# A change to a kernel

A Trainium2 kernel in raw Bass. Each change is traced through the code before it is run; then its result is given, and at the end why.

## The inputs

From the reference program:

~~~python
kernel_name = 'mk_gps_d1_gnn_r8_dc9ed9'
~~~

The reference program's inputs, by name, type and shape:

~~~text
x: float32 [6250, 256]
src: int32 [100000]
dst: int32 [100000]
L0_gnn_W: float32 [256, 256]
L0_gnn_b: float32 [256]
L0_mix_wq: float32 [256, 256]
L0_mix_bq: float32 [256]
L0_mix_wk: float32 [256, 256]
L0_mix_bk: float32 [256]
L0_mix_wv: float32 [256, 256]
L0_mix_bv: float32 [256]
L0_mix_wo: float32 [256, 256]
L0_mix_bo: float32 [256]
L0_ffn_gate_w: float32 [256, 8]
L0_ffn_gate_b: float32 [8]
L0_ffn_w1: float32 [8, 256, 1024]
L0_ffn_b1: float32 [8, 1024]
L0_ffn_w2: float32 [8, 1024, 256]
L0_ffn_b2: float32 [8, 256]
~~~

## The kernel

This version passes the check below. Parts that the changes do not touch are left out, as marked.

~~~python
from contextlib import ExitStack
import concourse.bass as bass
from concourse import mybir
F32 = mybir.dt.float32
F16 = mybir.dt.float16
I32 = mybir.dt.int32
ALU = mybir.AluOpType
ACT = mybir.ActivationFunctionType
AX = mybir.AxisListType.X
P = 128
D = 256
DK = D // P
# ... lines 13 to 17 left out
N = 6250
NT = -(-N // P)
# ... lines 20 to 34 left out
EBLK = -(-ECP // P)
# ... lines 36 to 40 left out
NX = 8
F = 1024
FC = F // P
# ... lines 44 to 49 stand in the diff
RB = 6
RING_X = -(-(RQ - FIRST) * G * D // DX) - 1
# ... lines 52 to 56 left out
T0 = 8
LEAD = 3
END = NT + BEHIND
J0 = END - T0
PLANNED = J0 + LEAD
JB = 4
FB = 4
PB = 8
GW = D + NX
BIG = 1.0e6
EPS = 1e-5
PAD_DST = 100000.0
MAGIC = 1.5 * 2.0 ** 23
# ... lines 70 to 76 stand in the diff
    w1_v = w1.rearrange("e (k p) f -> (e k) p f", p=P)
    with ExitStack() as ctx:
        def sb(name, shape, dt=F32):
            return ctx.enter_context(nc.sbuf_tensor(name, shape, dt))
# ... lines 81 to 99 left out
        iota_row = upper_of(P)
# ... lines 101 to 120 left out
        jrow = part_of(JB * ROW).rearrange("p (a d) -> p a d", a=JB)
# ... lines 122 to 126 left out
        fin = part_of(FB * D).rearrange("p (a d) -> p a d", a=FB)
        b2r = part_of(D)
# ... lines 129 to 147 left out
        gcon = sb("gcon", [P, 2, NX])
        xgs = sb("xgs", [P, NT, NX])
        std = sb("std", [P, NT])
        bqs = sb("bqs", [P, DK])
        gbs = sb("gbs", [P, NX])
# ... lines 153 to 157 left out
        expert_m8 = sb("expert_m8", [P, NX])
# ... lines 159 to 163 left out
        chunk_id = sb("chunk_id", [P, EBLK])
        chunk_i = sb("chunk_i", [P, EBLK], I32)
        lohi = sb("lohi", [NT, 2])
        new_col = sb("new_col", [NT, 1])
        spans = sb("spans", [1, 2, 64], I32)
        words = spans[0:1, 0, :]
# ... lines 170 to 176 stand in the diff
        sel_f = onehot[:, :, :, :].rearrange("p a b c -> p (a b c)").bitcast(F32)
        tile_iota = sb("tile_iota", [P, P])
        mv = sel_f[:, 0:2 * NT].rearrange("p (t a) -> p t a", a=2)
        rstd = sel_f[:, 2 * NT:3 * NT]
        iota_i = tile_iota[:, :].bitcast(I32)
# ... lines 182 to 184 left out
        rows_sb = sb("rows_sb", [P, RB, ROW])
        empty = rows_sb[:, 0, :]
        row_at = sb("row_at", [P, RB], I32)
        jtok = sb("jtok", [P, FB], I32)
        lg = sb("lg", [P, 5, NX])
# ... lines 190 to 204 stand in the diff
        pQ = bank("pQ")
        pH0 = bank("pH0")
        pH1 = bank("pH1")
        pY = bank("pY")
        pX = bank("pX")
        names = """w_in wg_ok w_late w_more w_big consts iota_ok ident_ok e_src e_dst e_padded e_f32 e_ps e_copied e_bound e_bt e_lohi
          e_rowps e_row e_newps e_new e_baseps spans_ok idx_ok x_pad zeroed tab_st rows_z ln_stats ln_std ln_rs ln_xn ln_xv
          xt_ps xt_sb ln_hi ln_dif ln_lo gw_wide gw_sb gc_in gc_ps gc_ok k_ps kb_ok ke_ok kk_ok kv_used gs_ok gt_ps gt_ok
# ... lines 213 to 219 stand in the diff
        x_in = [sem(f"x_in{i}") for i in range(BATCHES)]
        block = ctx.enter_context(nc.Block())
        class Chain:
            def __init__(self, eng, s, at=0):
                self.eng, self.s, self.n, self.at = eng, s, 0, at
            def __call__(self, ins):
                ins.then_inc(self.s, 1)
                self.n += 1
                self.eng.wait_ge(self.s, self.at + self.n)
            def mark(self, ins):
                ins.then_inc(self.s, 1)
                self.n += 1
            def wait(self):
                self.eng.wait_ge(self.s, self.at + self.n)
        def hold(eng, name):
            eng.sem_inc(S[name], 1)
# ... lines 236 to 241 left out
        def keys_ps(t):
            return (pT, pQ, pX, pY)[t % KB][:, 0:GW]
        def normed(eng, t):
            i, j = t // NB, t % NB
            if j < HALF_B:
                eng.wait_ge(S["ln_xn"], i * HALF_B + j + 1)
# ... lines 248 to 255 stand in the diff
                t0, n = i * NB, len(batch_tiles(i))
# ... lines 257 to 276 left out
            sp.dma_start(wks[:, :, D:GW], gate_w.rearrange("(k p) n -> p k n", p=P)).then_inc(S["w_late"], 16)
# ... lines 278 to 284 left out
            with nc.allow_non_contiguous_dma(reason="bias columns"):
# ... lines 286 to 288 left out
            sp.dma_start(bvs[0:1, :], bv.rearrange("(a n) -> a n", a=1)).then_inc(S["w_more"], 16)
# ... lines 290 to 296 stand in the diff
            sp.dma_start(xres, x_t[0, :, :]).then_inc(S["xr_in"], 16)
            def load_res(t, last=False):
                sp.wait_ge(S["tb_ok"], t)
                hold(sp, "sp_hold")
                if last:
                    sp.dma_start(xres[0:LAST, :], x[(NT - 1) * P:N, :]).then_inc(S["xr_in"], 16)
                else:
                    sp.dma_start(xres, x_t[bass.ds(t, 1), :, :].rearrange("t p d -> p (t d)")).then_inc(S["xr_in"], 16)
            def store_x1(t, last=False):
                sp.wait_ge(S["x1_ok"], t + 1)
                hold(sp, "sp_hold")
                if last:
                    sp.dma_start(out[(NT - 1) * P:N, :], rows_sb[0:LAST, t % RB, 0:D]).then_inc(S["row_st"], 16)
                else:
                    sp.dma_start(out_t[bass.ds(t, 1), :, :].rearrange("t p d -> p (t d)"),
                                 rows_sb[:, bass.ds(t % RB, 1), 0:D].rearrange("p a d -> p (a d)")).then_inc(S["row_st"], 16)
# ... lines 313 to 315 left out
            def load_rows(j, scattered, first=False):
                sp.wait_ge(S["plan_ok"], j + 1)
                hold(sp, "sp_hold")
                tile = load_plan(sp, j, 0)
                sp.wait_ge(S["scat_done"], scattered)
# ... lines 321 to 326 left out
                sp.dma_start(jrow[:, bass.ds(j % JB, 1), :].rearrange("p a d -> p (a d)"),
                             rows_t[bass.ds(tile, 1), :, :].rearrange("t p d -> p (t d)")).then_inc(S["j_in"], 16)
            def load_weights(j, first=False):
                e = load_plan(sp, j, 1)
                for h, (used, name) in enumerate((("h0_ps", "w1a_in"), ("h1_ps", "w1b_in"))):
# ... lines 332 to 334 left out
                    sp.dma_start(w1b[:, h, :, :], w1_v[bass.ds(e * DK, DK), :, h * 512:h * 512 + 512].rearrange("k p f -> p k f")).then_inc(S[name], 16)
            def load_bias(j, first=False):
                e = load_plan(sp, j, 1)
                if not first:
                    sp.wait_ge(S["y_sb"], j)
                    hold(sp, "sp_hold")
                sp.dma_start(b2r, b2[bass.ds(e, 1), :].broadcast_to([P, D])).then_inc(S["b2_in"], 16)
            def load_out(e):
                sp.dma_start(w2s[:, bass.ds(e * FC * D, FC * D)].rearrange("p (c d) -> p c d", c=FC),
                             w2[bass.ds(e, 1), :, :].rearrange("e (c p) d -> p (e c) d", p=P)).then_inc(S["w_big"], 16)
            def step(t, rows=True, weights=True, bias=True, big=False):
                if not isinstance(t, int) or 1 <= t <= NT:
                    store_x1(t - 1, isinstance(t, int) and t == NT)
                if rows:
                    load_rows(t - T0 + 2, t * 16 - 16, rows == "first")
                if not isinstance(t, int) or t + 1 < NT:
                    load_res(t + 1, isinstance(t, int) and t + 1 == NT - 1)
                if weights:
                    load_weights(t - T0 + 1, weights == "first")
                if bias:
                    load_bias(t - T0, bias == "first")
                if big:
                    load_out(t)
                if not isinstance(t, int) or 1 <= t <= NT:
                    stored(t - 1)
# ... lines 360 to 375 left out
            end = sp.value_load(last_job, min_val=J0, max_val=J0 + NX * JOBS)
# ... lines 377 to 379 left out
            sp.wait_ge(S["fin_sc"], end * 16 + 32)
# ... lines 381 to 383 left out
        def _(g):
            g.memset(edges[:, 0:ESTG].bitcast(I32), int(PAD_DST)).then_inc(S["e_padded"], 1)
            g.memset(edges[:, ESTG:2 * ESTG].bitcast(I32), 0).then_inc(S["e_padded"], 1)
            g.memset(xall[:, NT - 1, 0:D], 0.0).then_inc(S["x_pad"], 1)
            g.iota(iota_i, [[1, P]], base=0, channel_multiplier=0).then_inc(S["iota_ok"], 1)
            g.iota(chunk_i[:, :], [[P, EBLK]], base=0, channel_multiplier=1).then_inc(S["iota_ok"], 1)
            g.memset(ident[:, :], 0.0).then_inc(S["consts"], 1)
            g.memset(tri[:, :], 1.0).then_inc(S["consts"], 1)
# ... lines 392 to 412 stand in the diff
                    g.tensor_scalar(xall[:, t, 0:D], xall[:, t, 0:D], mv[:, t, 0:1], rstd[:, t:t + 1],
                                    ALU.subtract, ALU.mult).then_inc(S["ln_xn"], 1)
# ... lines 415 to 423 left out
            def finish(j):
                g.wait_ge(S["fin_sc"], j * 16 + 16)
                g.sem_inc(S["fin_free"], 1)
                g.wait_ge(S["fin_ok"], j + 1)
                hold(g, "pool_hold")
                def send(b):
                    g.indirect_dma_start(out[:, :], bass.IndirectOffsetOnAxis(ap=jtok[:, b:b + 1], axis=0),
                                         fin[:, b, :], None,
                                         bounds_check=N - 1, oob_is_err=False).then_inc(S["fin_sc"], 16)
                pick((g.snap(j % FB), 0), FB, send)
            def event(t, done_r):
                g.wait_ge(S["scat_done"], t * 16 + 16)
                g.sem_inc(S["row_free"], 1)
                g.wait_ge(S["row_ok"], t + 1)
# ... lines 438 to 444 stand in the diff
                    g.reg_add(done_r, done_r, 1)
                    g.sem_inc(S["pool_hold"], 1)
            def load_end(reg, t):
                g.load(reg, words[0:1, bass.ds(t, 1)])
                w = g.snap(reg)
                g.reg_mov(reg, w // PACK + w % PACK)
                g.reg_add(reg, reg, -1)
            def events(tile, tend, done_r, f):
                with g.While(lambda: g.snap(tend) < f - LAG):
# ... lines 454 to 460 left out
            def copy_idx(i, half):
                o = half * HALF
                g.tensor_copy(idx[:, o:o + HALF], src_t[:, bass.ds((i % TURNS) * IDX + o, HALF)]).then_inc(S["idx_ok"], 1)
            def gather(i, q, tile=None, tend=None, done_r=None):
# ... lines 465 to 474 left out
                for j in range(G):
                    g.indirect_dma_start(gathered[:, s * G + j, :], None, table[:, :],
                                         bass.IndirectOffsetOnAxis(ap=idx[:, q * G + j:q * G + j + 1], axis=0)).then_inc(landed[s], 16)
# ... lines 478 to 502 left out
            end = g.value_load(last_job, min_val=J0, max_val=J0 + NX * JOBS)
            with g.Fori(NT - T0, end + 1) as j:
                finish(j)
        @block.scalar
        def _(a):
# ... lines 508 to 510 left out
            a.dma_start(w_last, gnn_w[DC:D, :].broadcast_to([P, D])).then_inc(S["w_in"], 16)
            a.dma_start(wos[:, :, 0:D], wo.rearrange("(k p) n -> p k n", p=P)).then_inc(S["w_in"], 16)
# ... lines 513 to 519 stand in the diff
                a.activation(std[:, t0:t0 + n], mv[:, t0:t0 + n, 1], ACT.Sqrt, bias=eps[:, 0:1]).then_inc(S["ln_std"], 1)
            def columns_out(t):
                a.wait_ge(S["xt_ps"], t + 1)
                a.activation(xts[:, t, :, :].rearrange("p k n -> p (k n)"), turned(t), ACT.Copy).then_inc(S["xt_sb"], 1)
            def high(t):
                normed(a, t)
                a.activation(tall[:, t, 0:DC], xall[:, t, 0:DC], ACT.Copy).then_inc(S["ln_hi"], 1)
            def low(t):
                a.wait_ge(S["ln_dif"], t + 1)
                a.activation(tall[:, t, D:D + DC], dif[:, t % NB, 0:DC], ACT.Copy, scale=LO).then_inc(S["ln_lo"], 1)
            std_(0)
            std_(1)
            for t in range(NT + 2):
# ... lines 533 to 540 left out
                if t == 3 * NB:
                    for w, b in enumerate((pH0, pH1)):
                        a.wait_ge(S["gw_wide"], w + 1)
                        a.activation(turned_w[:, w, :, :].rearrange("p k n -> p (k n)"), b[:, :], ACT.Copy).then_inc(S["gw_sb"], 1)
            def features(t, b):
                a.wait_ge(S["kb_ok"], t + 1)
                a.activation(kr[:, b, :], kb[:, b, :], ACT.Relu)
                a.activation(kb[:, b, :], kb[:, b, :], ACT.Exp).then_inc(S["ke_ok"], 1)
# ... lines 549 to 559 left out
            a.activation(ksr[0:1, :], pX[0:1, 0:D], ACT.Copy).then_inc(S["gt_ok"], 1)
            a.wait_ge(S["m_ps"], 1)
            for k in range(DK):
                a.activation(ms[:, k, :], (pQ, pT)[k][:, 0:GW], ACT.Copy).then_inc(S["ms_ok"], 1)
            def ready(t):
                a.wait_ge(S["rdeg_ok"], t + 1)
                a.sem_inc(S["act_hold"], 1)
                a.activation(ss, pA[:, 0:D], ACT.Copy, scale=rdeg[:, 0:1]).then_inc(S["ah_ok"], 1)
            def query(t, den=True):
                if isinstance(t, int) and t == 0:
                    a.wait_ge(S["qd_ps"], 1)
                else:
                    a.wait_ge(S["qf_ok"], t)
                    a.sem_inc(S["act_hold"], 1)
                    a.wait_ge(S["qd_ps"], t + 1)
                for out_, f in ((qr, ACT.Relu), (qe, ACT.Exp)):
                    for k in range(DK):
                        ins = a.activation(out_[:, k * P:(k + 1) * P], pQ[:, k * P:(k + 1) * P], f, bias=bqs[:, k:k + 1])
                ins.then_inc(S["qe_ok"], 1)
            def divisor(t):
                a.wait_ge(S["qd_ps"], t + 2)
                a.activation(qn, pQ[:, D:2 * D], ACT.Identity, bias=eps[:, 1:2]).then_inc(S["dn_ok"], 1)
            def deviation(t):
                a.wait_ge(S["st_ok"], t + 1)
# ... lines 584 to 596 stand in the diff
                a.activation(cols[:, lo:hi], pT[:, lo:hi], ACT.Copy).then_inc(S["t_sb"], 1)
            def hidden(j):
                e = load_plan(a, j, 1)
                for h, (name, ph) in enumerate((("h0_ps", pH0), ("h1_ps", pH1))):
                    a.wait_ge(S[name], j + 1)
                    for c in range(FC // 2):
# ... lines 603 to 609 stand in the diff
                if inner or t + 1 < NT:
                    query(t + 1)
                if inner or t < NT:
                    divisor(t)
                if turn:
# ... lines 615 to 631 stand in the diff
            a.wait_ge(S["tail_ok"], 1)
# ... lines 633 to 642 stand in the diff
            def turn_edges(a):
                pe.wait_ge(S["e_f32"], a + 1)
                for b in range(EBLK):
                    o = ((pT, pQ), (pX, pY))[a][b // 4][:, (b % 4) * P:(b % 4 + 1) * P]
                    ins = pe.transpose(o, edge_f(a)[:, b, :], ident[:, :])
                ins.then_inc(S["e_ps"], 1)
            def turn(t):
# ... lines 650 to 690 left out
            pe.matmul(pX[0:NT, 0:1], new_row[0:1, 0:NT], ident[0:1, 0:1], start=True, stop=True).then_inc(S["e_newps"], 1)
# ... lines 692 to 714 left out
            with pe.register("held") as at_r, pe.register("pair") as pair_r, pe.register("now") as now_r, pe.register("last") as last_r:
# ... lines 716 to 788 left out
                def expert(j):
                    e = load_plan(pe, j, 1)
                    if not isinstance(j, int) or j >= 1:
                        pe.wait_ge(S["y_sb"], j)
# ... lines 793 to 819 left out
                def step(t, turn=True, work=True, out_=True):
                    inner = not isinstance(t, int)
                    if inner or 1 <= t <= NT:
                        ins = project_sum(t - 1)
                    else:
                        pe.wait_ge(S["t_sb"], t)
                    if inner or 2 <= t:
                        ins = count(t - 2)
                    if inner or t >= 1:
                        ins.then_inc(S["px_ps"], 1)
                    if inner or t < NT:
                        pe.wait_ge(S["qf_ok"], t + 1)
                        pe.sem_inc(S["pe_hold"], 1)
                        if inner or t + 1 < NT:
                            query(t + 1)
                        divisor(t).then_inc(S["qd_ps"], 1)
                    if out_:
                        expert(t - T0 - 1)
                    if work:
                        hidden(t - T0)
                    if inner or t < NT:
                        ins = turn_sums(t)
                    if turn:
                        ins = turn_rows(t - T0 + 1)
                    ins.then_inc(S["t_ps"], 1)
                    if inner or t + 1 < NT:
                        sum_start(load_span(t + 1))
                        sum_rest()
# ... lines 848 to 908 left out
                end = pe.value_load(last_job, min_val=J0, max_val=J0 + NX * JOBS)
                expert(n + (J0 - 2))
                pe.wait_ge(S["t_sb"], end + (END - J0))
# ... lines 912 to 915 left out
        def _(v):
            c = Chain(v, S["dve_c"])
            v.wait_ge(S["iota_ok"], 2)
            c.mark(v.tensor_copy(iota_row[:, :], iota_i))
            c.mark(v.tensor_scalar(expert_m8[:, :], iota_i[:, 0:NX], float(-NX), None, ALU.add))
            c.mark(v.tensor_copy(chunk_id[:, :], chunk_i[:, :]))
            c.mark(v.memset(cnt16[:, :], 0.0))
            v.wait_ge(S["ident_ok"], 2)
# ... lines 924 to 932 stand in the diff
            def edge_limits():
# ... lines 934 to 942 stand in the diff
                b0, b1_ = ((pT, pQ), (pX, pY))[a]
# ... lines 944 to 949 left out
            def rest(t):
# ... lines 951 to 953 left out
                v.tensor_tensor(dif[:, t % NB, 0:DC], xall[:, t, 0:DC], tall[:, t, 0:DC], ALU.subtract).then_inc(S["ln_dif"], 1)
# ... lines 955 to 979 left out
            for i in range(BATCHES):
                t0, n = i * NB, len(batch_tiles(i))
                v.wait_ge(S["ln_std"], i + 1)
                v.reciprocal(rstd[:, t0:t0 + n], std[:, t0:t0 + n]).then_inc(S["ln_rs"], 1)
                v.wait_ge(S["ln_rs"], i + 1)
                for t in batch_tiles(i)[HALF_B:]:
                    v.tensor_scalar(xall[:, t, 0:D], xall[:, t, 0:D], mv[:, t, 0:1], rstd[:, t:t + 1],
                                    ALU.subtract, ALU.mult).then_inc(S["ln_xv"], 1)
# ... lines 988 to 1052 left out
            c(v.tensor_scalar(base_row[0:1, 0:NT], pT[0:1, 0:NT], float(EQ), None, ALU.mult))
            c.mark(v.tensor_tensor(new_row[0:1, 0:NT], lh_row[0:1, 1, 0:NT], lh_row[0:1, 0, 0:NT], ALU.subtract))
            c(v.tensor_tensor(lh_row[0:1, 0, 0:NT], lh_row[0:1, 0, 0:NT], base_row[0:1, 0:NT], ALU.add))
            c.mark(v.scalar_tensor_tensor(words[0:1, 0:NT], lh_row[0:1, 0, 0:NT], float(PACK), new_row[0:1, 0:NT], ALU.mult, ALU.add))
            c.mark(v.tensor_copy(ends[0:1, 0, :], lh_row[0:1, 0, 0:NT]))
            c.mark(v.tensor_tensor(ends[0:1, 2, :], lh_row[0:1, 0, 0:NT], new_row[0:1, 0:NT], ALU.add))
            c.mark(v.scalar_tensor_tensor(ends[0:1, 1, :], new_row[0:1, 0:NT], float(EARLY), lh_row[0:1, 0, 0:NT], ALU.min, ALU.add))
# ... lines 1060 to 1066 stand in the diff
                v.tensor_tensor(kb[:, b, :], keys_ps(t)[:, 0:D], bks, ALU.add).then_inc(S["kb_ok"], 1)
# ... lines 1068 to 1074 stand in the diff
                v.reg_mov(pair_r, 1)
                def one_hot(ch, wait=True):
                    n = v.snap(pair_r)
                    if wait:
                        v.wait_ge(S["oh_slots"], n)
                    v.tensor_tensor(onehot[:, n % OQ, :, :],
                                    tile_iota[:, :].rearrange("p (a n) -> p a n", a=1).broadcast_to([P, G, P]),
                                    dst_t[:, bass.ds(ch % EQ * G, G)].rearrange("p (g a) -> p g a", a=1).broadcast_to([P, G, P]),
                                    ALU.is_equal).then_inc(S["oh_ready"], 1)
# ... lines 1084 to 1089 left out
                def early():
                    one_hots(v.snap(first_r), v.snap(mid_r), wait=False)
                def some():
                    mid, end = v.snap(mid_r), v.snap(end_r)
                    with v.If(mid < end):
                        one_hot(mid)
                        v.reg_add(mid_r, mid_r, 1)
                        v.sem_inc(S["dve_hold"], 1)
                def late():
                    mid, end = v.snap(mid_r), v.snap(end_r)
                    with v.If(mid < end):
                        one_hots(mid, end)
                        v.sem_inc(S["dve_hold"], 1)
                def next_tile(t):
                    load_ends(t + 1)
                    v.wait_ge(S["oh_ready"], v.snap(pair_r))
                    v.sem_inc(S["dve_hold"], 1)
                    p = part("tile_c", t)
# ... lines 1108 to 1115 left out
                def shares(t):
# ... lines 1117 to 1123 left out
                    v.tensor_tensor(qn, qf, qn, ALU.mult).then_inc(S["qn_ok"], 1)
                def degrees(t):
# ... lines 1126 to 1131 left out
                    v.reciprocal(rdeg[:, :], deg[:, :]).then_inc(S["rdeg_ok"], 1)
                def combine(t):
                    v.wait_ge(S["ah_ok"], t + 1)
                    hold(v, "dve_hold")
                    v.scalar_tensor_tensor(ss, pA[:, D:2 * D], rdeg[:, 1:2], ss, ALU.mult, ALU.add).then_inc(S["s_ok"], 1)
# ... lines 1137 to 1140 left out
                def node_out(t):
                    k = part("x1_c", t)
                    v.wait_ge(S["tb_ok"], t + 1)
                    hold(v, "dve_hold")
                    v.wait_ge(S["row_stored"], t + 1)
                    hold(v, "dve_hold")
                    v.wait_ge(S["row_free"], t + 1)
                    hold(v, "dve_hold")
# ... lines 1149 to 1155 stand in the diff
                    assert k.n == K["x1_c"]
                    hold(v, "dve_hold")
                    v.bn_aggr(sc[:, 0:2], stats[:, 0, 0, :]).then_inc(S["st_ok"], 1)
                def route(t):
# ... lines 1160 to 1173 stand in the diff
                def place(t):
                    k = part("place_c", t)
                    v.wait_ge(S["oh_ok"], t + 1)
                    hold(v, "dve_hold")
                    v.wait_ge(S["ex_ok"], t + 1)
                    hold(v, "dve_hold")
                    k.mark(v.reciprocal(rows_sb[:, t % RB, C_PRB:C_PRB + 1], sc[:, 5:6]))
                    v.wait_ge(S["px_ps"], t + 2)
                    hold(v, "dve_hold")
# ... lines 1183 to 1230 stand in the diff
                    v.sem_inc(S["j_free"], 1)
                def step(t, planned=True, job=True):
                    inner = not isinstance(t, int)
                    if inner or t < NT:
                        late()
                        degrees(t)
                    if inner or t + 1 < NT:
                        next_tile(t)
                    if inner or t < NT:
                        combine(t)
                    if inner or 1 <= t <= NT:
                        node_out(t - 1)
                    if inner or t >= 2:
                        place(t - 2)
                    if planned:
                        plan(t - T0 + LEAD, 1.0 if isinstance(t, int) and t == END - 1 else float(P))
                    if inner or t >= 1:
                        v.sem_inc(S["px_free"], 1)
                    if inner or t < NT:
                        shares(t)
                    if inner or t + 1 < NT:
                        queries(t + 1)
                    if inner or t < NT:
                        residual(t)
                    if inner or 1 <= t <= NT:
                        route(t - 1)
                    if job:
                        post(t - T0 - 1)
# ... lines 1259 to 1286 left out
                v.wait_ge(S["ms_ok"], 2)
# ... lines 1288 to 1293 stand in the diff
                v.sem_inc(S["j_free"], JB)
                queries(0)
                some()
                step(0, False, False)
                step(1, False, False)
                with v.Fori(2, T0 - LEAD) as t:
                    step(t, False, False)
                with v.Fori(T0 - LEAD, T0 + 1) as t:
                    step(t, True, False)
                with v.Fori(T0 + 1, NT - 1) as t:
                    step(t)
# ... lines 1305 to 1311 stand in the diff
                c(v.tensor_reduce(sc[0:1, 0:1], lg[0:1, 0, :], AX, ALU.add))
                c.mark(v.tensor_scalar(tail_n, sc[0:1, 0:1], float(LEAD), None, ALU.add))
                c(v.tensor_scalar(last_job, sc[0:1, 0:1], float(J0 + LEAD - 1), None, ALU.add))
                v.sem_inc(S["tail_ok"], 1)
                n = v.value_load(tail_n, min_val=LEAD, max_val=NX * JOBS)
                plan(PLANNED, 1.0)
                plan(PLANNED + 1, 1.0)
                with v.Fori(0, n) as i:
                    post(i + (J0 - 1))
                    plan(i + (PLANNED + 2), 1.0)
                end = v.value_load(last_job, min_val=J0, max_val=J0 + NX * JOBS)
# ... lines 1323 to 1344 left out
~~~

## The check

Each version is built for the chip and then run in the instruction-level simulator with its race detector on. The run must end, and the outputs must be finite and agree with the reference within bounds. A version can fail by a data race, a semaphore race, a deadlock, NaN or inf, wrong values, a read of memory that it has not written, or a refusal by the build. The simulator fills memory that was never written with NaN and refuses most reads of bytes that still belong to an earlier tile.

## Change 1, to the kernel above

~~~diff
--- before.py
+++ after.py
@@ -44,6 +44,8 @@
 CAP = 977
 SLOTS = 1024
 JOBS = SLOTS // P
+ES = 16
+ROWS = NX * ES * P
 LO = 2048.0
 ROW = D + 4
 C_RSTD, C_NMR, C_PRB, C_TOK = D, D + 1, D + 2, D + 3
@@ -70,7 +72,7 @@
 def gps_block(nc, x, src, dst, gnn_w, gnn_b, wq, bq, wk, bk, wv, bv, wo, bo,
               gate_w, gate_b, w1, b1, w2, b2, out):
     table = nc.dram_tensor("table", [NT * P, 2 * D], F16).ap()
-    rows = nc.dram_tensor("rows", [NX * SLOTS + P, ROW], F32).ap()
+    rows = nc.dram_tensor("rows", [ROWS, ROW], F32).ap()
     rows_t = rows.rearrange("(s p) d -> s p d", p=P)
     x_t = x[0:(NT - 1) * P, :].rearrange("(t p) d -> t p d", p=P)
     out_t = out[0:(NT - 1) * P, :].rearrange("(t p) d -> t p d", p=P)
@@ -170,7 +172,7 @@
         rounds = spans[0:1, 1, 0:1]
         last_job = spans[0:1, 1, 1:2]
         tail_n = spans[0:1, 1, 2:3]
-        planw = sb("planw", [1, PB * 2], I32)
+        planw = sb("planw", [1, PB], I32)
         ends = sb("ends", [1, 3, NT], I32)
         idx = sb("idx", [P, IDX], I32)
         onehot = sb("onehot", [P, OQ, G, P], F16)
@@ -190,15 +192,13 @@
         sc = sb("sc", [P, 12])
         oh16 = sb("oh16", [P, NX], F16)
         cnt16 = sb("cnt16", [P, NX], F16)
-        rn = sb("rn", [P, 2])
         sd = sb("sd", [P, 1])
-        tok = sb("tok", [P, 1])
-        wts = sb("wts", [1, NX + 1])
-        pend = sb("pend", [1, NX + 1])
-        psel = sb("psel", [1, NX + 1])
-        pst = sb("pst", [1, 3, NX + 1])
-        ptmp = sb("ptmp", [1, 2, NX + 1])
-        pout = sb("pout", [1, 4])
+        tok_i = sb("tok_i", [P, NT], I32)
+        neg_inf = sb("neg_inf", [P, 1])
+        first_row = sb("first_row", [1, NX])
+        next_tile_ = sb("next_tile_", [1, NX])
+        pend = sb("pend", [1, 2, NX])
+        pout = sb("pout", [1, 1])
         pA = bank("pA")
         pD = bank("pD")
         pT = bank("pT")
@@ -213,7 +213,7 @@
           kvt_ps kvt_ok m_ps ms_ok bo_in slots relayed oh_slots oh_ready agg_done rdeg_ok ah_ok s_ok xr_in tb_ok
           qd_ps qe_ok qf_ok dn_ok qn_ok px_ps px_free t_ps t_sb x1_ok st_ok sd_ok nmx_ok ex_ok oh_ok row_ok row_st
           row_stored row_free scat_done plan_ok tail_ok w1a_in w1b_in b2_in j_in j_free xj_ok h0_ps h1_ps h_sb y_ps y_sb
-          fin_ok fin_sc fin_free dve_c tile_c agg_c share_c x1_c route_c place_c plan_c post_c sp_hold act_hold dve_hold
+          fin_ok fin_sc fin_free dve_c tile_c agg_c share_c x1_c route_c place_c plan_c post_c b2_ok sp_hold act_hold dve_hold
           pool_hold pe_hold""".split()
         S = {n: sem(n) for n in names}
         landed = [sem(f"landed{j}") for j in range(RQ)]
@@ -248,8 +248,8 @@
             else:
                 eng.wait_ge(S["ln_xv"], i * HALF_B + j - HALF_B + 1)
         def load_plan(eng, j, k):
-            top = NX * SLOTS // P if k == 0 else NX - 1
-            return eng.value_load(planw[0:1, bass.ds(j % PB * 2 + k, 1)], min_val=0, max_val=top)
+            tile = eng.value_load(planw[0:1, bass.ds(j % PB, 1)], min_val=0, max_val=(NX - 1) * ES + JOBS)
+            return tile if k == 0 else eng.snap(tile // ES)
         @block.sync
         def _(sp):
             def load_x(i):
@@ -290,7 +290,7 @@
             sp.dma_start(gbs[:, :], gate_b.partition_broadcast(P)).then_inc(S["w_more"], 16)
             sp.wait_ge(S["rows_z"], 2)
             for i in range(1, NX):
-                sp.dma_start(rows_t[i * JOBS:(i + 1) * JOBS, :, :].rearrange("s p d -> p s d"),
+                sp.dma_start(rows_t[i * ES + 1:i * ES + 1 + JOBS, :, :].rearrange("s p d -> p s d"),
                              empty.rearrange("p (a d) -> p a d", a=1).broadcast_to([P, JOBS, ROW])).then_inc(S["zeroed"], 16)
             sp.wait_ge(S["ms_ok"], 2)
             sp.dma_start(bob, bo.partition_broadcast(P)).then_inc(S["bo_in"], 16)
@@ -392,21 +392,23 @@
             g.memset(c16[:, 1:4, :], 1.0).then_inc(S["consts"], 1)
             g.memset(zero16, 0.0).then_inc(S["consts"], 1)
             g.memset(eps[:, 0:1], EPS).then_inc(S["consts"], 1)
+            g.iota(tok_i[:, :], [[P, NT]], base=0, channel_multiplier=1).then_inc(S["consts"], 1)
+            g.memset(neg_inf[:, :].bitcast(I32), -(1 << 23)).then_inc(S["consts"], 1)
             g.memset(eps[:, 1:2], 1e-6).then_inc(S["consts"], 1)
             g.memset(xall[:, :, D:DX], 1.0).then_inc(S["consts"], 1)
             g.memset(tall[:, :, DC:D], 1.0).then_inc(S["consts"], 1)
             g.memset(tall[:, :, D + DC:2 * D], 0.0).then_inc(S["consts"], 1)
             g.memset(empty[:, 0:C_TOK], 0.0).then_inc(S["rows_z"], 1)
             g.memset(empty[:, C_TOK:ROW].bitcast(I32), N).then_inc(S["rows_z"], 1)
-            g.wait_ge(S["consts"], 9)
+            g.wait_ge(S["consts"], 11)
             g.affine_select(out=ident[:, :], in_=ident[:, :], compare_op=ALU.not_equal, fill=1.0, base=0,
                             pattern=[[-1, P]], channel_multiplier=1).then_inc(S["ident_ok"], 1)
             g.affine_select(out=tri[:, :], in_=tri[:, :], compare_op=ALU.is_ge, fill=0.0, base=0,
                             pattern=[[1, P]], channel_multiplier=-1).then_inc(S["ident_ok"], 1)
             g.wait_ge(S["rows_z"], 2)
-            g.dma_start(rows_t[0:JOBS, :, :].rearrange("s p d -> p s d"),
+            g.dma_start(rows_t[1:1 + JOBS, :, :].rearrange("s p d -> p s d"),
                         empty.rearrange("p (a d) -> p a d", a=1).broadcast_to([P, JOBS, ROW])).then_inc(S["scat_done"], 16)
-            g.dma_start(rows_t[NX * JOBS, :, :], empty).then_inc(S["fin_sc"], 16)
+            g.dma_start(rows_t[0, :, :], empty).then_inc(S["fin_sc"], 16)
             for i in range(BATCHES):
                 g.wait_ge(S["ln_rs"], i + 1)
                 for t in batch_tiles(i)[0:HALF_B]:
@@ -438,7 +440,7 @@
                 hold(g, "pool_hold")
                 def send(b):
                     g.indirect_dma_start(rows[:, :], bass.IndirectOffsetOnAxis(ap=row_at[:, b:b + 1], axis=0), rows_sb[:, b, :], None,
-                                         bounds_check=NX * SLOTS - 1, oob_is_err=False).then_inc(S["scat_done"], 16)
+                                         bounds_check=ROWS - 1, oob_is_err=False).then_inc(S["scat_done"], 16)
                 pick((g.snap(t % RB), 0), RB, send)
                 with g.If(T0 - 1 < t):
                     finish(g.snap(done_r))
@@ -513,7 +515,7 @@
             a.dma_start(gws[:, :, :], gate_w.rearrange("(k p) n -> p k n", p=P)).then_inc(S["w_in"], 16)
             with nc.allow_non_contiguous_dma(reason="bias columns"):
                 a.dma_start(gbias[:, :], bo.rearrange("(k p) -> p k", p=P)).then_inc(S["w_in"], 16)
-            a.wait_ge(S["consts"], 9)
+            a.wait_ge(S["consts"], 11)
             def std_(i):
                 t0, n = i * NB, len(batch_tiles(i))
                 a.wait_ge(S["ln_stats"], i + 1)
@@ -584,13 +586,18 @@
                 a.activation(sd[:, 0:1], sc[:, 1:2], ACT.Sqrt, bias=eps[:, 0:1]).then_inc(S["sd_ok"], 1)
             def softmax(t):
                 a.wait_ge(S["nmx_ok"], t + 1)
-                a.activation(lg[:, 1, :], lg[:, 0, :], ACT.Exp, bias=sc[:, 4:5], accum_out=sc[:, 5:6]).then_inc(S["ex_ok"], 1)
+                a.activation(rows_sb[:, t % RB, C_TOK:C_TOK + 1].bitcast(I32), tok_i[:, bass.ds(t, 1)], ACT.Copy)
+                a.activation(lg[:, 1, :], lg[:, 0, :], ACT.Exp, bias=sc[:, 4:5], scale=-1.0, accum_out=sc[:, 5:6]).then_inc(S["ex_ok"], 1)
             def job_rows(j):
                 a.wait_ge(S["j_in"], j * 16 + 16)
                 a.sem_inc(S["act_hold"], 1)
                 a.activation(xj, jrow[:, j % JB, 0:D], ACT.Identity,
                              scale=jrow[:, j % JB, C_RSTD:C_RSTD + 1],
                              bias=jrow[:, j % JB, C_NMR:C_NMR + 1]).then_inc(S["xj_ok"], 1)
+            def job_bias(j):
+                a.wait_ge(S["b2_in"], j * 16 + 16)
+                a.sem_inc(S["act_hold"], 1)
+                a.activation(b2r, b2r, ACT.Copy, scale=jrow[:, j % JB, C_PRB:C_PRB + 1]).then_inc(S["b2_ok"], 1)
             def columns(t, node, job):
                 a.wait_ge(S["t_ps"], t + 1)
                 lo, hi = 0 if node else D, 2 * D if job else D
@@ -603,7 +610,7 @@
                         ins = a.activation(hs[:, h * FC // 2 + c, :], ph[:, c * P:(c + 1) * P], ACT.Relu,
                                            bias=b1s[:, bass.ds(e * FC + h * FC // 2 + c, 1)])
                     ins.then_inc(S["h_sb"], 1)
-            def step(t, turn=True, work=True):
+            def step(t, turn=True, work=True, out_=True):
                 inner = not isinstance(t, int)
                 if inner or t < NT:
                     ready(t)
@@ -615,17 +622,20 @@
                     job_rows(t - T0 + 1)
                 if inner or 1 <= t <= NT:
                     deviation(t - 1)
+                if out_:
+                    job_bias(t - T0 - 1)
                 if work:
                     hidden(t - T0)
                 columns(t, inner or t < NT, turn)
                 if inner or 1 <= t <= NT:
                     softmax(t - 1)
             query(0)
-            step(0, False, False)
+            step(0, False, False, False)
             with a.Fori(1, T0 - 1) as t:
-                step(t, False, False)
-            step(T0 - 1, True, False)
-            with a.Fori(T0, NT - 1) as t:
+                step(t, False, False, False)
+            step(T0 - 1, True, False, False)
+            step(T0, True, True, False)
+            with a.Fori(T0 + 1, NT - 1) as t:
                 step(t)
             for t in range(NT - 1, END):
                 step(t)
@@ -633,10 +643,13 @@
             n = a.value_load(tail_n, min_val=LEAD, max_val=NX * JOBS)
             with a.Fori(0, n - 1) as i:
                 job_rows(i + (J0 + 1))
+                job_bias(i + (J0 - 1))
                 hidden(i + J0)
                 columns(i + END, False, True)
             end = a.value_load(last_job, min_val=J0, max_val=J0 + NX * JOBS)
+            job_bias(n + (J0 - 2))
             hidden(end)
+            job_bias(end)
         @block.tensor
         def _(pe):
             pe.wait_ge(S["ident_ok"], 2)
@@ -924,9 +937,6 @@
             c.mark(v.tensor_copy(tri16, tri[:, :]))
             c.mark(v.memset(ks[:, :, :], 0.0))
             c.mark(v.memset(spans[:, :, :], 1 << 30))
-            c.mark(v.memset(pend[:, :], float(P)))
-            c.mark(v.memset(pst[:, 0, :], 0.0))
-            c.mark(v.memset(pst[:, 2, NX:NX + 1], 0.0))
             def edge_values(a):
                 v.wait_ge(S[("e_dst", "e_src")[a]], 48)
                 v.tensor_copy(edge_f(a).rearrange("p b e -> p (b e)"), edge_f(a).bitcast(I32).rearrange("p b e -> p (b e)")).then_inc(S["e_f32"], 1)
@@ -934,9 +944,8 @@
                 v.wait_ge(S["e_f32"], 2)
                 c.mark(v.tensor_reduce(cmin[:, :], edge_f(0), AX, ALU.min))
                 c(v.tensor_reduce(cmax[:, :], edge_f(0), AX, ALU.max))
-                c.mark(v.tensor_scalar(wts[0:1, :], iota_row[0:1, 0:NX + 1], -1.0, float(NX + 1), ALU.mult, ALU.add))
-                c.mark(v.tensor_scalar(pst[0:1, 1, :], iota_row[0:1, 0:NX + 1], float(JOBS), None, ALU.mult))
-                c.mark(v.tensor_copy(pst[0:1, 2, 0:NX], iota_row[0:1, 0:NX]))
+                c.mark(v.tensor_scalar(first_row[0:1, :], iota_row[0:1, 0:NX], float(ES * P), float(P), ALU.mult, ALU.add))
+                c.mark(v.tensor_scalar(next_tile_[0:1, :], iota_row[0:1, 0:NX], float(ES), 1.0, ALU.mult, ALU.add))
             def edge_columns(a):
                 v.wait_ge(S["e_ps"], a + 1)
                 t = (dst_t, src_t)[a]
@@ -1060,7 +1069,7 @@
             c(v.tensor_scalar(rounds, base_row[0:1, NT - 1:NT], 1.0 / BODY, float(TURNS), ALU.mult, ALU.add))
             v.sem_inc(S["spans_ok"], 1)
             c.mark(v.tensor_copy(tile_iota[:, :], iota_row[:, :]))
-            c(v.tensor_copy(tok[:, :], chunk_id[:, 0:1]))
+            c(v.tensor_scalar(gcon[:, 0, :], gcon[:, 0, :], -1.0, None, ALU.mult))
             def keys(t, b):
                 v.wait_ge(S["k_ps"], t + 1)
                 c.mark(v.scalar_tensor_tensor(xgs[:, t, :], keys_ps(t)[:, D:GW], std[:, t:t + 1], xgs[:, t, :], ALU.mult, ALU.add))
@@ -1068,7 +1077,7 @@
             def features(t, b):
                 v.wait_ge(S["ke_ok"], t + 1)
                 v.scalar_tensor_tensor(kr[:, b, :], kb[:, b, :], 1.0, kr[:, b, :], ALU.min, ALU.add).then_inc(S["kk_ok"], 1)
-            K = {"agg_c": 2, "share_c": 1, "x1_c": 2, "route_c": 8, "place_c": 10, "tile_c": 1, "plan_c": 8, "post_c": 6}
+            K = {"agg_c": 2, "share_c": 1, "x1_c": 2, "route_c": 6, "place_c": 6, "tile_c": 1, "plan_c": 5, "post_c": 4}
             def part(name, t):
                 return Chain(v, S[name], t * K[name])
             with v.register("pair_v") as pair_r, v.register("first") as first_r, v.register("early_end") as mid_r, v.register("end") as end_r:
@@ -1149,7 +1158,7 @@
                     v.wait_ge(S["px_ps"], t + 1)
                     hold(v, "dve_hold")
                     v.tensor_tensor(rows_sb[:, t % RB, 0:D], pX[:, 0:D], tb, ALU.add).then_inc(S["x1_ok"], 1)
-                    k.mark(v.tensor_tensor(lg[:, 4, :], pX[:, D:GW], xgs[:, t, :], ALU.add))
+                    k.mark(v.scalar_tensor_tensor(lg[:, 4, :], pX[:, D:GW], -1.0, xgs[:, t, :], ALU.mult, ALU.subtract))
                     v.wait_ge(S["x1_ok"], t + 1)
                     hold(v, "dve_hold")
                     k(v.bn_stats(stats[:, 0, 0, :], rows_sb[:, t % RB, 0:D]))
@@ -1160,14 +1169,15 @@
                     k = part("route_c", t)
                     v.wait_ge(S["sd_ok"], t + 1)
                     hold(v, "dve_hold")
-                    k(v.reciprocal(rn[:, 0:1], sd[:, 0:1]))
-                    k(v.scalar_tensor_tensor(rn[:, 1:2], sc[:, 0:1], -1.0, rn[:, 0:1], ALU.mult, ALU.mult))
-                    k(v.scalar_tensor_tensor(lg[:, 2, :], gcon[:, 0, :], rn[:, 1:2], gbs[:, :], ALU.mult, ALU.add))
-                    k(v.scalar_tensor_tensor(lg[:, 0, :], lg[:, 4, :], rn[:, 0:1], lg[:, 2, :], ALU.mult, ALU.add))
-                    k.mark(v.tensor_copy(rows_sb[:, t % RB, C_RSTD:C_NMR + 1], rn[:, :]))
-                    k(v.tensor_reduce(sc[:, 3:4], lg[:, 0, :], AX, ALU.max))
-                    v.tensor_scalar(sc[:, 4:5], sc[:, 3:4], -1.0, None, ALU.mult).then_inc(S["nmx_ok"], 1)
-                    k(v.scalar_tensor_tensor(lg[:, 2, :], lg[:, 0, :], sc[:, 3:4], expert_m8[:, :], ALU.is_ge, ALU.mult))
+                    r_std, r_nmr = (rows_sb[:, t % RB, a:a + 1] for a in (C_RSTD, C_NMR))
+                    k(v.reciprocal(r_std, sd[:, 0:1]))
+                    k(v.scalar_tensor_tensor(r_nmr, sc[:, 0:1], -1.0, r_std, ALU.mult, ALU.mult))
+                    k(v.scalar_tensor_tensor(lg[:, 2, :], gcon[:, 0, :], r_nmr, gbs[:, :], ALU.mult, ALU.add))
+                    k(v.scalar_tensor_tensor(lg[:, 0, :], lg[:, 4, :], r_std, lg[:, 2, :], ALU.mult, ALU.add))
+                    v.tensor_reduce(sc[:, 4:5], lg[:, 0, :], AX, ALU.min).then_inc(S["nmx_ok"], 1)
+                    v.wait_ge(S["nmx_ok"], t + 1)
+                    hold(v, "dve_hold")
+                    k(v.scalar_tensor_tensor(lg[:, 2, :], lg[:, 0, :], sc[:, 4:5], expert_m8[:, :], ALU.is_le, ALU.mult))
                     k(v.tensor_reduce(sc[:, 6:7], lg[:, 2, :], AX, ALU.min))
                     v.tensor_scalar(oh16[:, :], expert_m8[:, :], sc[:, 6:7], None, ALU.is_equal).then_inc(S["oh_ok"], 1)
                     assert k.n == K["route_c"]
@@ -1183,48 +1193,38 @@
                     k(v.tensor_tensor(lg[:, 3, :], pX[:, GW:GW + NX], oh16[:, :], ALU.mult))
                     k.mark(v.tensor_reduce(sc[:, 7:8], lg[:, 3, :], AX, ALU.add))
                     k.mark(v.tensor_tensor(cnt16[:, :], cnt16[:, :], oh16[:, :], ALU.add))
-                    k(v.tensor_scalar(sc[:, 8:9], sc[:, 6:7], float(SLOTS), float(NX * SLOTS - 1), ALU.mult, ALU.add))
-                    k.mark(v.tensor_copy(rows_sb[:, t % RB, C_TOK:C_TOK + 1].bitcast(I32), tok[:, :]))
                     k.mark(v.tensor_scalar(sc[:, 9:10], sc[:, 7:8], float(CAP), BIG, ALU.is_gt, ALU.mult))
-                    k(v.tensor_tensor(sc[:, 8:9], sc[:, 8:9], sc[:, 7:8], ALU.add))
-                    k.mark(v.tensor_scalar(tok[:, :], tok[:, :], float(P), None, ALU.add))
-                    k(v.tensor_tensor(row_at[:, bass.ds(t % RB, 1)], sc[:, 8:9], sc[:, 9:10], ALU.add))
+                    k(v.scalar_tensor_tensor(sc[:, 8:9], sc[:, 6:7], float(ES * P), sc[:, 7:8], ALU.mult, ALU.add))
                     assert k.n == K["place_c"], k.n
-                    v.sem_inc(S["row_ok"], 1)
+                    v.scalar_tensor_tensor(row_at[:, bass.ds(t % RB, 1)], sc[:, 8:9], float(NX * ES * P + P - 1), sc[:, 9:10],
+                                           ALU.add, ALU.add).then_inc(S["row_ok"], 1)
                 def plan(j, least=float(P)):
                     k = part("plan_c", j)
-                    k(v.scalar_tensor_tensor(pend[0:1, 0:NX], pX[0:1, GW + NX:GW + 2 * NX], float(CAP), pst[0:1, 0, 0:NX], ALU.min, ALU.subtract))
-                    k(v.scalar_tensor_tensor(ptmp[0:1, 0, :], pend[0:1, :], least, wts[0:1, :], ALU.is_ge, ALU.mult))
-                    k(v.tensor_reduce(pout[0:1, 0:1], ptmp[0:1, 0, :], AX, ALU.max))
-                    k(v.tensor_scalar(psel[0:1, :], wts[0:1, :], pout[0:1, 0:1], None, ALU.is_equal))
-                    k(v.tensor_tensor(ptmp[0:1, :, :], pst[0:1, 1:3, :],
-                                      psel[0:1, :].rearrange("p (a n) -> p a n", a=1).broadcast_to([1, 2, NX + 1]), ALU.mult))
-                    k.mark(v.scalar_tensor_tensor(pst[0:1, 0, 0:NX], psel[0:1, 0:NX], float(P), pst[0:1, 0, 0:NX], ALU.mult, ALU.add))
-                    k(v.tensor_reduce(pout[0:1, 2:4], ptmp[0:1, :, :], AX, ALU.add))
-                    k(v.tensor_tensor(pst[0:1, 1, 0:NX], psel[0:1, 0:NX], pst[0:1, 1, 0:NX], ALU.add))
+                    k(v.scalar_tensor_tensor(pend[0:1, 0, :], pX[0:1, GW + NX:GW + 2 * NX], float(CAP), first_row[0:1, :], ALU.min, ALU.add))
+                    k(v.scalar_tensor_tensor(pend[0:1, 0, :], next_tile_[0:1, :], float(-P), pend[0:1, 0, :], ALU.mult, ALU.add))
+                    k(v.scalar_tensor_tensor(pend[0:1, 1, :], pend[0:1, 0, :], least, next_tile_[0:1, :], ALU.is_ge, ALU.mult))
+                    k(v.tensor_reduce(pout[0:1, 0:1], pend[0:1, 1, :], AX, ALU.max))
+                    k.mark(v.scalar_tensor_tensor(next_tile_[0:1, :], next_tile_[0:1, :], pout[0:1, 0:1], next_tile_[0:1, :], ALU.is_equal, ALU.add))
                     assert k.n == K["plan_c"], k.n
-                    v.tensor_copy(planw[0:1, bass.ds(j % PB * 2, 2)], pout[0:1, 2:4]).then_inc(S["plan_ok"], 1)
+                    v.tensor_copy(planw[0:1, bass.ds(j % PB, 1)], pout[0:1, 0:1]).then_inc(S["plan_ok"], 1)
                 def post(j):
                     k = part("post_c", j)
                     y1, mask, yc = y[:, 0, :], y[:, 1, :].bitcast(I32), y[:, 2, :]
-                    same = fin[:, j % FB, :]
                     v.wait_ge(S["y_ps"], j + 1)
                     v.sem_inc(S["dve_hold"], 1)
-                    v.wait_ge(S["b2_in"], j * 16 + 16)
+                    v.wait_ge(S["b2_ok"], j + 1)
                     v.sem_inc(S["dve_hold"], 1)
-                    v.tensor_tensor(y1, pY[:, 0:D], b2r, ALU.add).then_inc(S["y_sb"], 1)
+                    v.scalar_tensor_tensor(y1, pY[:, 0:D], jrow[:, j % JB, C_PRB:C_PRB + 1], b2r, ALU.mult, ALU.add).then_inc(S["y_sb"], 1)
                     v.wait_ge(S["y_sb"], j + 1)
                     v.sem_inc(S["dve_hold"], 1)
-                    k(v.tensor_scalar(y1, y1, jrow[:, j % JB, C_PRB:C_PRB + 1], None, ALU.mult))
+                    k.mark(v.tensor_scalar(mask, y1, 0.0, 0.0, ALU.mult, ALU.is_equal))
+                    k(v.tensor_scalar(yc, y1, 1.0e4, -1.0e4, ALU.min, ALU.max))
+                    k(v.scalar_tensor_tensor(yc, y1, neg_inf[:, 0:1], yc, ALU.is_ge, ALU.mult))
+                    hold(v, "dve_hold")
+                    k(v.copy_predicated(yc, mask, y1))
+                    assert k.n == K["post_c"], k.n
                     v.wait_ge(S["fin_free"], j + 1)
                     v.sem_inc(S["dve_hold"], 1)
-                    k.mark(v.tensor_scalar(mask, y1, 0.0, 0.0, ALU.mult, ALU.is_equal))
-                    k.mark(v.tensor_scalar(yc, y1, 1.0e4, -1.0e4, ALU.min, ALU.max))
-                    k(v.tensor_tensor(same, y1, y1, ALU.is_equal))
-                    k(v.tensor_tensor(yc, yc, same, ALU.mult))
-                    hold(v, "dve_hold")
-                    k(v.copy_predicated(yc, mask, y1))
-                    assert k.n == K["post_c"], k.n
                     v.tensor_copy(jtok[:, bass.ds(j % FB, 1)], jrow[:, j % JB, C_TOK:C_TOK + 1].bitcast(I32))
                     v.tensor_tensor(fin[:, j % FB, :], yc, jrow[:, j % JB, 0:D], ALU.add).then_inc(S["fin_ok"], 1)
                     v.wait_ge(S["fin_ok"], j + 1)
@@ -1288,6 +1288,7 @@
                 v.wait_ge(S["zeroed"], 16 * (NX - 1))
                 v.wait_ge(S["scat_done"], 16)
                 v.wait_ge(S["bo_in"], 16)
+                c(v.tensor_scalar(gbs[:, :], gbs[:, :], -1.0, None, ALU.mult))
                 v.sem_inc(S["row_stored"], RB)
                 v.sem_inc(S["row_free"], RB - 1)
                 v.sem_inc(S["fin_free"], FB - 1)
@@ -1305,7 +1306,9 @@
                 for t in range(NT - 1, END):
                     step(t)
                 c.wait()
-                c(v.scalar_tensor_tensor(lg[0:1, 0, :], pX[0:1, GW + NX:GW + 2 * NX], float(CAP), pst[0:1, 0, 0:NX], ALU.min, ALU.subtract))
+                v.wait_ge(S["plan_c"], PLANNED * K["plan_c"])
+                c(v.scalar_tensor_tensor(lg[0:1, 0, :], pX[0:1, GW + NX:GW + 2 * NX], float(CAP), first_row[0:1, :], ALU.min, ALU.add))
+                c(v.scalar_tensor_tensor(lg[0:1, 0, :], next_tile_[0:1, :], float(-P), lg[0:1, 0, :], ALU.mult, ALU.add))
                 c(v.tensor_scalar(lg[0:1, 0, :], lg[0:1, 0, :], 1.0 / P, (P - 1) / (2.0 * P), ALU.mult, ALU.add))
                 c(v.tensor_scalar(lg[0:1, 0, :], lg[0:1, 0, :], MAGIC, None, ALU.add))
                 c(v.tensor_scalar(lg[0:1, 0, :], lg[0:1, 0, :], -MAGIC, None, ALU.add))
~~~

### Trace

1. Inventory, in diff order.
 - Constants: `ES = 16`, `ROWS = NX * ES * P` = 16384.
 - `rows` is resized; `planw` shrinks to `[1, PB]`.
 - `rn`, `tok`, `wts`, `psel`, `pst`, `ptmp` go; `tok_i`, `neg_inf`, `first_row`, `next_tile_` arrive; `pend` and `pout` change shape.
 - Semaphore `b2_ok` is added.
 - `load_plan` reads one word.
 - SP zeroing moves to tiles `i * ES + 1` onward.
 - Pool adds an iota and a memset on `consts` (9 to 11) and moves its zeroing.
 - The scatter bound becomes `ROWS - 1`; ACT waits for 11.
 - ACT writes the token column, negates the softmax scale, and gains `job_bias`; its step and tail calls change.
 - DVE: `pst`/`pend` memsets are removed, the new tables are built, and `gcon`/`gbs` are negated.
 - `K` counts change; `node_out`, `route`, `place`, `plan`, `post` and the tail count are rewritten.

2. Row addressing. `sc[:, 6:7]` is e-8, from -8 to -1. The old address was (e-8)·1024 + 8191 + rank. The new one is (e-8)·2048 + 16384 + 127 + rank = 2048e + 128 + rank - 1. Rank 1 of expert 0 gives row 128, the start of tile 1, which is the first zeroed tile of expert 0. Rank 977 of expert 7 gives 14336 + 128 + 976 = 15440, below 16384. A dropped token adds 1e6 and exceeds the bound. The addressing agrees.

3. Planner arithmetic. `first_row` is 2048e + 128 and `next_tile_` is 16e + 1, so count + first_row - 128·next_tile starts at the count. The max picks a ready tile; with none ready it is 0, which is the empty tile at row 0, zeroed by the `fin_sc` DMA. `is_equal` against 0 matches no `next_tile_`, since the smallest is 1. The largest useful tile is 112 + 8 = 120, the stated `max_val`, and `tile // ES` gives 7. In `plan` four calls wait and one is a mark: 5, as in `K`. The unwaited `next_tile_` update is followed in the next plan by a waiting first instruction that reads only `pX` and `first_row`. The tail has its own `plan_c` wait.

4. Is the token column written by ACT safe? `node_out(t)` waits `row_free`, and `softmax(t)` waits `nmx_ok` at t+1, which follows it on DVE. The write is followed on ACT by the Exp that increments `ex_ok`, and `place` waits `ex_ok` before `row_ok`. The visible `features` uses the same pattern (Relu unsignalled, Exp signalled), and ACT's queue is strict FIFO.

5. `job_bias` and deadlock. At ACT step t it handles job t-T0-1. SP loads that bias in step t-1 after `y_sb` reaches t-T0-1, which comes from `post(t-T0-2)` in DVE step t-1. No printed line there needs ACT step t. The first trip is job 0 at T0+1. The last static one is END-1-T0-1 = J0-2. The tail covers J0-1 to J0+n-3, then n+J0-2, then `end` = J0+n-1: no gap. `post(j)` waits `b2_ok`, and the next load waits `y_sb`, so `b2r` is ordered. Its `jrow` slot is held until `post` raises `j_free`.

6. `route`. The six `k` calls are reciprocal, r_nmr, two logits, mask and minimum: 6, as in `K`. The reduce into `sc[:, 4:5]` is outside the chain, but `v.wait_ge(S["nmx_ok"], t + 1)` stands before its reader. Signs: `lg[4]` is -pX - xgs, with `gcon` and `gbs` negated, so the minimum replaces the maximum and `scale=-1.0` with bias min gives exp(l - max). Whether hidden lines read `gcon` or `gbs` otherwise is not shown.

7. `post`. Mask is marked, then `yc` waits for both, the -inf compare waits, and the predicated copy waits: 4. The pattern -(1<<23) is 0xFF800000, which is -inf; a NaN `y1` compares false. Whether the simulator objects to a deliberate -inf operand is not shown.

8. `place`, in the new order:
 - `k.mark(...reciprocal...)`, n = 1.
 - `k(... lg[:, 3, :] ...)`, n = 2, waited.
 - `k.mark(v.tensor_reduce(sc[:, 7:8], ...))`, n = 3, no wait.
 - `k.mark(... cnt16 ...)`, n = 4, no wait.
 - `k.mark(v.tensor_scalar(sc[:, 9:10], sc[:, 7:8], ...))`, n = 5.
 - `k(v.scalar_tensor_tensor(sc[:, 8:9], sc[:, 6:7], ..., sc[:, 7:8], ...))`, n = 6, waiting only afterwards.
 The count agrees with `K`. Is there a wait between the write of `sc[:, 7:8]` and its reads?

9. Formerly `k(v.tensor_scalar(sc[:, 8:9], sc[:, 6:7], ...))` stood just after the `cnt16` mark. It did not read `sc[:, 7:8]`, and its wait covered n = 5, so it closed the reduce before the capacity compare. The diff removes it. The printed hunk is contiguous, so no unseen line stands between. For t = 0, `place_c` has been waited only to 2 when the compare issues; in general only to 6t + 2, while the reduce signals 6t + 3. `cnt16` carries no wait either.

10. Does DVE program order close it? The Trainium skill's VectorE page says the DRAIN does not make a same-engine read-after-write safe. It does record that one intervening DVE op removed the stale read in its measurement, and `cnt16` is one such op before the compare. That is a timing observation and not a wait; the race detector looks for an ordering. The kernel pays a wait for every other visible DVE dependency, including `plan_c` at the tail, where more than one instruction may intervene.

11. The last `row_at` instruction increments `row_ok` itself; the wait at n = 6 before it covers both of its inputs. Nothing there repairs the earlier reads.

12. Ranking. Step 9 is present on every `place` call from t = 0 and does not depend on data: write and read of `sc[:, 7:8]` on DVE without a semaphore between them. Values would likely be right if the simulator runs DVE in order, so the race detector is the forecast way of failing. The remaining doubt is whether it accepts a same-engine pair one instruction apart. The -inf constant is a lesser risk. The forecast is a data race.

Verdict before the run: it fails with a data race (chance of passing: 14 in 100).

### Result

The version failed with a data race.

~~~text
RaceCondition: Single-core race (core 0)
READ(sc) without proper synchronization with prior op WRITE(sc) which is DVE instruction #507, but this READ is only synchronized with DVE instructions through #506.
Prior Instruction I-12339 : DVE TensorReduce wait:S[place_c]>=R[DVE_tmp_12336] out=[dt.float32@sc_set+7:[[12, 128], [1, 1]]] in=[dt.float32@lg_set+24:[[40, 128], [1, 8]]] op=AluOpType.add axis=AxisListType.X  update:S[place_c]++1
Current Instruction I-12341 : DVE TensorScalarPtr out=[dt.float32@sc_set+9:[[12, 128], [1, 1]]] in=[dt.float32@sc_set+7:[[12, 128], [1, 1]], 977, 1000000] op0=AluOpType.is_gt reverse0=False op1=AluOpType.mult reverse1=False apply_transpose=False is_tensor_scalar_addr=False is_scalar_tensor_tensor=False is_tensor_tensor_scan=False negate_second_output=False  update:S[place_c]++1
~~~

## Why change 1 failed

Another version passed the same check. Against the failing version (the hunks that bear on the fault; 4 others are left out):

~~~diff
--- before.py
+++ after.py
@@ -1192,7 +1190,7 @@
                     hold(v, "dve_hold")
                     k(v.tensor_tensor(lg[:, 3, :], pX[:, GW:GW + NX], oh16[:, :], ALU.mult))
                     k.mark(v.tensor_reduce(sc[:, 7:8], lg[:, 3, :], AX, ALU.add))
-                    k.mark(v.tensor_tensor(cnt16[:, :], cnt16[:, :], oh16[:, :], ALU.add))
+                    k(v.tensor_tensor(cnt16[:, :], cnt16[:, :], oh16[:, :], ALU.add))
                     k.mark(v.tensor_scalar(sc[:, 9:10], sc[:, 7:8], float(CAP), BIG, ALU.is_gt, ALU.mult))
                     k(v.scalar_tensor_tensor(sc[:, 8:9], sc[:, 6:7], float(ES * P), sc[:, 7:8], ALU.mult, ALU.add))
                     assert k.n == K["place_c"], k.n
~~~

In `place`, `k.mark(v.tensor_reduce(sc[:, 7:8], ...))` raises `place_c` to 6t + 3 but does not wait. `k.mark(... cnt16 ...)` raises it to 6t + 4, also without a wait. Next, `v.tensor_scalar(sc[:, 9:10], sc[:, 7:8], float(CAP), BIG, ...)` reads the reduce's output, while DVE has waited only to 6t + 2. The message names this pair: I-12339 is DVE #507, and the read I-12341 is synchronized only through #506.

In the original passing kernel, `k(v.tensor_scalar(sc[:, 8:9], sc[:, 6:7], ...))` stood between them. It did not read `sc[:, 7:8]`, and its wait at count 5 covered the reduce. Change 1 folded it into a later instruction and lost that wait.

The repair turns the `cnt16` mark into `k(...)`. Its wait to 6t + 4 covers the reduce before both the compare and the following `sc[:, 8:9]` instruction read it. This is a real ordering, so it cures the race.

The deciding rule comes from the message and the VectorE page: a same-engine read after write on DVE needs a wait or an explicit drain, and the per-op DRAIN does not supply that ordering. Harm on a chip is unclear. That page measured stale reads between consecutive ops and found that one intervening DVE op removed them. Here `cnt16` intervenes, and this kernel was not run on a chip.

The trace in hindsight. The forecast was right. Step 9 decided it: the removed `sc[:, 8:9]` call carried the wait at 5, leaving 6t + 2 waited against the reduce's 6t + 3; steps 8 and 10 support it. Recounts hold: 15440 for the last kept row, tile 120, six `place_c` increments, and tail bias jobs through J0 + n - 1.

The result settles the doubt left in step 12: one intervening instruction does not satisfy the checker. Step 6's question about unseen uses of `gcon` and `gbs` stays open, since those lines and the other hunks of the passing version are not printed. Step 7's doubt about the -inf operand stays open too: the failing run reported only the race.

To carry over. When an edit removes or merges an instruction in a chain where some calls wait and others only mark, list which earlier marked writes its wait covered, and check that each later reader still has a wait reaching that count, even on the same engine.
